# A change to a kernel

A Trainium2 kernel in raw Bass. Each change is traced through the code before it is run; then its result is given, and at the end why.

## The inputs

From the reference program:

~~~python
kernel_name = 'mk_decoder_postln_d2_seqx_r8_21abf2'
~~~

The reference program's inputs, by name, type and shape:

~~~text
x: float32 [2, 512, 128]
ctx_768: float32 [2, 77, 96]
mask_1x1xSxS2_bk0: bool [1, 1, 512, 77]
L0_attn_ln_g: float32 [128]
L0_attn_ln_b: float32 [128]
L0_attn_Wq: float32 [128, 128]
L0_attn_bq: float32 [128]
L0_attn_Wk: float32 [128, 128]
L0_attn_bk: float32 [128]
L0_attn_Wv: float32 [128, 128]
L0_attn_bv: float32 [128]
L0_attn_Wo: float32 [128, 128]
L0_attn_bo: float32 [128]
L0_xattn_ln_gamma: float32 [128]
L0_xattn_ln_beta: float32 [128]
L0_xattn_Wq: float32 [128, 1024]
L0_xattn_Wkv: float32 [96, 2048]
L0_xattn_Wo: float32 [1024, 128]
L0_xattn_bo: float32 [128]
L0_ffn_shared_w1: float32 [512, 128]
L0_ffn_shared_b1: float32 [512]
L0_ffn_shared_w2: float32 [128, 512]
L0_ffn_shared_b2: float32 [128]
L0_ffn_router_w: float32 [8, 128]
L0_ffn_router_b: float32 [8]
L0_ffn_spec_w1: float32 [8, 512, 128]
L0_ffn_spec_b1: float32 [8, 512]
L0_ffn_spec_w2: float32 [8, 128, 512]
L0_ffn_spec_b2: float32 [8, 128]
L1_attn_ln_w: float32 [128]
L1_attn_ln_b: float32 [128]
L1_attn_Wq: float32 [128, 128]
L1_attn_Wk: float32 [128, 128]
L1_attn_Wv: float32 [128, 256]
L1_attn_Wb: float32 [128, 4]
L1_attn_o_norm_w: float32 [64]
L1_attn_Wo: float32 [256, 128]
L1_xattn_Wq: float32 [128, 128]
L1_xattn_bq: float32 [128]
L1_xattn_Wk: float32 [96, 128]
L1_xattn_bk: float32 [128]
L1_xattn_Wv: float32 [96, 128]
L1_xattn_bv: float32 [128]
L1_xattn_Wo: float32 [128, 128]
L1_xattn_bo: float32 [128]
L1_xattn_ln_gamma: float32 [128]
L1_xattn_ln_beta: float32 [128]
L1_ffn_gate_w: float32 [8, 128]
L1_ffn_expert_gate: float32 [8, 352, 128]
L1_ffn_expert_up: float32 [8, 352, 128]
L1_ffn_expert_down: float32 [8, 128, 352]
L1_ffn_shared_gate: float32 [352, 128]
L1_ffn_shared_up: float32 [352, 128]
L1_ffn_shared_down: float32 [128, 352]
~~~

## The kernel

This version passes the check below. Parts that the changes do not touch are left out, as marked.

~~~python
import numpy as np
import concourse.bass as bass
from concourse import mybir
from contextlib import ExitStack
FP = mybir.dt.float32
U32 = mybir.dt.uint32
I32 = mybir.dt.int32
U8 = mybir.dt.uint8
F16 = mybir.dt.float16
ALU = mybir.AluOpType
ACT = mybir.ActivationFunctionType
AX = mybir.AxisListType
P = 128
B, S, D = 2, 512, 128
HT = S // P
NT = B * HT
CTX, CD = 77, 96
# ... lines 18 to 20 left out
NE = E + 1
# ... lines 22 to 24 left out
F1C = [(0, 128), (128, 128), (256, 96)]
GH, GK, GV = 4, 32, 64
CH = 32
NC = S // CH
NM = HT * GH
EH = 16
EP = EH * CTX
EK = (EP + P - 1) // P
# ... lines 33 to 40 left out
ROFF = {}
_o = 0
for _n, _w in ROWS:
    ROFF[_n] = (_o, _w)
    _o += _w
RTOT = _o
# ... lines 47 to 54 left out
def program(nc, a):
    ctx = ExitStack()
    with ctx:
# ... lines 58 to 61 left out
        ps = ctx.enter_context(nc.psum_tensor("ps", [P, 8, 512], FP))
        tabs = sb("tabs", [P, TTOT])
        cols = sb("cols", [P, len(COLS)])
        rows = sb("rows", [P, RTOT])
        spread = sb("spread", [CTX, EK * P])
        ctxT = sb("ctxT", [CD, B * CTX])
# ... lines 68 to 73 left out
        w1f = sb("w1f", [P, NE * F0])
# ... lines 75 to 82 left out
        we = sb("we", [P, 2, 128])
        wekv = sb("wekv", [CD, 256])
        def tab(n):
            return tabs[:, TOFF[n][0]:TOFF[n][0] + TOFF[n][1]]
# ... lines 87 to 90 left out
        ident = tab("ident")
        z = sb("z", [P, NT, D])
        xT = sb("xT", [P, B * S])
        res = sb("res", [P, NT, D])
        pre = sb("pre", [P, NT, D])
        bn6 = sb("bn6", [P, NT, 6])
        bn2 = sb("bn2", [P, NT, 2])
        rt = sb("rt", [P, 3, 64])
        arena = sb("arena", [P, ARENA])
        hid = sb("hid", [P, 2, 4, 512])
# ... lines 101 to 131 left out
        d_qk = cut(2, HT, 8, GK)
        d_r = cut(2, HT, GH, GV + GK)
        d_u = cut(2, HT, GH, GV)
        d_w = cut(2, HT, GH * GK)
        d_S = cut(NC, 2, GV)
        d_P = cut(2 * NM, CH)
        pbd = cut(2 * NM, 128)
# ... lines 139 to 144 left out
        mbd = w1f[:, 0:2 * NM * 128].rearrange("p (m j) -> p m j", j=128)
# ... lines 146 to 159 stand in the diff
        f_dn = arena[:, FD:FW].bitcast(F16).rearrange("p (s e f) -> p s e f", s=2, e=NE)
        xs, hp = [], []
# ... lines 162 to 178 left out
        def s(name):
            if name not in sems:
                sems[name] = sem(name)
            return sems[name]
        LOADS = [("x", res[:, :, :], a["x"].rearrange("(t p) d -> p t d", p=P)),
# ... lines 184 to 199 left out
                 ("spread", spread[:, :], a["spread"])]
        def need(eng, *names):
# ... lines 202 to 207 stand in the diff
            return slice(half * S, half * S + S)
        def til(half):
            return slice(half * HT, half * HT + HT)
# ... lines 211 to 233 left out
        def r_e(half):
            return sm[:, 160 + 32 * half:192 + 32 * half].rearrange("p (t e) -> p t e", e=E)
# ... lines 236 to 252 left out
        def _(pool):
# ... lines 254 to 256 left out
            def split(n):
# ... lines 258 to 263 left out
                nc.gpsimd.tensor_tensor(dst[:, 1], stage, dst[:, 0], ALU.subtract).then_inc(s("w_split"), 1)
            split(0)
            split(1)
            for t in range(NT):
                pool.wait_ge(s("b_max"), t + 1)
                nc.gpsimd.tensor_tensor(
# ... lines 270 to 272 left out
                    ALU.subtract).then_inc(s("b_sub"), 1)
# ... lines 274 to 278 left out
            nc.gpsimd.memset(inv_x[:, 0:CH * CH:CH + 1], 1.0).then_inc(s("d_zero"), 1)
            nc.gpsimd.memset(w2f[:, 0:2 * NM * 128], 0.0)
            nc.gpsimd.memset(pbd, 0.0)
            nc.gpsimd.memset(d_S[:, 0, :, :], 0.0).then_inc(s("d_zero"), 1)
            pool.wait_ge(s("d_zero"), 3)
            pool.wait_ge(s("d_pt"), 1)
            for c in range(4):
                q = slice(CH * c, CH * c + CH)
                ins = nc.gpsimd.tensor_tensor(pbd[q, :, q], d_P[q, :, :],
# ... lines 288 to 301 stand in the diff
                turn(A, half, "a_g", "a_b")
# ... lines 303 to 355 left out
            def split_x(which, half):
                use = (F, H)[which]
                turn(use, half)
                act.wait_ge(s("xT_ready"), nth(use, half))
                if which:
                    act.wait_ge(s("w_split"), 12)
                nc.scalar.activation(xs[which][:, half, 0, :], xT[:, tok(half)], ACT.Copy, scale=XS).then_inc(
                    s("x_high"), 1)
            def r_exp(which, half):
                act.wait_ge(s("r_shift"), 2 * which + half + 1)
                nc.scalar.activation(r_e(half), r_e(half), ACT.Exp).then_inc(s("r_exp"), 1)
            split_x(0, 0)
            r_exp(0, 0)
            for half in range(2):
                for e in range(NE):
# ... lines 371 to 376 left out
                    for c in range(C0 + 1):
# ... lines 378 to 384 left out
                        if c >= 1:
# ... lines 386 to 392 stand in the diff
                        turn(G, 0, "d_g", "d_b")
# ... lines 394 to 397 left out
            for half in range(2):
# ... lines 399 to 401 left out
                for t in range(HT):
                    act.wait_ge(s("d_qkv"), HT * half + t + 1)
                    nc.scalar.activation(hid[:, half, t, :], ps[:, 4 * half + t, :], ACT.Silu).then_inc(
# ... lines 405 to 408 left out
            for half in range(2):
                for w in range(3):
                    act.wait_ge(s("d_turn_ps"), 3 * half + w + 1)
                    nc.scalar.activation(d_T[:, half, w, :], ps[:, 4 * half + w, :], ACT.Copy).then_inc(
                        s("d_turn"), 1)
            act.wait_ge(s("d_ab"), 1)
# ... lines 415 to 420 stand in the diff
                for t in range(HT):
                    nc.scalar.activation(d_u[:, half, t, :, :], uw[:, t, :, 0:GV], ACT.Copy)
                    ins = nc.scalar.activation(d_w[:, half, t, :].rearrange("p (h k) -> p h k", h=GH),
                                               uw[:, t, :, GV:96], ACT.Copy)
                ins.then_inc(s("d_uw"), 1)
# ... lines 426 to 442 stand in the diff
            for i in range(NT + 2):
                if i < NT:
                    act.wait_ge(s("e_sc"), i + 1)
                    act.wait_ge(s("e_scale"), i // HT + 1)
# ... lines 447 to 463 left out
                if 2 <= i:
                    t = i - 2
# ... lines 466 to 476 stand in the diff
                act.wait_ge(s("f_h"), n + 1)
                if g >= 2:
                    act.wait_ge(s("f_y"), g - 1)
                nc.scalar.activation(hp[1][0:w, g % 2, 0, c, :], hid[0:w, g % 2, c, :], ACT.Copy).then_inc(
                    s("f_high"), 1)
            for n in range(6 * NE):
                g, c = divmod(n, 3)
                w = F1C[c][1]
                if g >= 2:
                    act.wait_ge(s("f_low"), n - 5)
                act.wait_ge(s("f_gate_ps"), n + 1)
                nc.scalar.activation(hid[0:w, g % 2, c, :], ps[0:w, 2 * (n % 2), :], ACT.Silu,
# ... lines 489 to 494 stand in the diff
            done = [0]
            def link(ins):
                done[0] += 1
                ins.then_inc(s("dve_chain"), 1)
                dve.wait_ge(s("dve_chain"), done[0])
            def bc(ap, shape):
                return ap.to_broadcast(shape)
            def inv_sqrt(v, y, w):
                link(nc.vector.tensor_scalar(w.bitcast(U32), v.bitcast(U32), 1, None,
                                             ALU.logical_shift_right))
                link(nc.vector.tensor_scalar(y.bitcast(I32), w.bitcast(I32), -1.0, MAGIC, ALU.mult, ALU.add))
                for _ in range(3):
                    link(nc.vector.tensor_tensor(w, y, y, ALU.mult))
                    link(nc.vector.scalar_tensor_tensor(w, w, -0.5, v, ALU.mult, ALU.mult))
                    link(nc.vector.scalar_tensor_tensor(y, w, 1.5, y, ALU.add, ALU.mult))
            def norm(src, dst, half):
                for t in range(HT * half, HT * half + HT):
                    ins = nc.vector.bn_stats(bn6[:, t, :], src[:, t, :])
                link(ins)
                for t in range(HT * half, HT * half + HT):
                    ins = nc.vector.bn_aggr(bn2[:, t, :], bn6[:, t, :])
                link(ins)
                v, w, y = rt[:, 0, 0:HT], rt[:, 1, 0:HT], rt[:, 2, 0:HT]
                link(nc.vector.tensor_scalar(v, bn2[:, til(half), 1], 1e-5, None, ALU.add))
                inv_sqrt(v, y, w)
                for t in range(HT):
                    ins = nc.vector.tensor_scalar(dst[:, HT * half + t, :], src[:, HT * half + t, :],
                                                  bn2[:, HT * half + t, 0:1], y[:, t:t + 1],
                                                  ALU.subtract, ALU.mult)
                return ins
            def rowb(n, k):
                return row(n).unsqueeze(1).to_broadcast([P, k, ROFF[n][1]])
            def shift(which, half, extra):
                L, Ex = r_l(half), r_e(half)
                dve.wait_ge(s("r_logit"), 2 * which + half + 1)
                lp = ps[:, 6 + half, 0:HT * E].rearrange("p (t e) -> p t e", e=E)
                if extra is None:
                    link(nc.vector.tensor_copy(L, lp))
                else:
                    link(nc.vector.tensor_tensor(L, lp, rowb(extra, HT), ALU.add))
                m = sm[:, 300:304]
                link(nc.vector.tensor_reduce(m, L, AX.X, ALU.max))
                nc.vector.tensor_tensor(Ex, L, m.unsqueeze(2).to_broadcast([P, HT, E]),
                                        ALU.subtract).then_inc(s("r_shift"), 1)
            def route(which, half, eps):
                L, Ex, m = r_l(half), r_e(half), sm[:, 300:304]
                dve.wait_ge(s("r_exp"), 2 * which + half + 1)
                link(nc.vector.tensor_reduce(m, Ex, AX.X, ALU.add))
                link(nc.vector.reciprocal(sm[:, 308:312], m))
                link(nc.vector.tensor_tensor(L, Ex, sm[:, 308:312].unsqueeze(2).to_broadcast([P, HT, E]),
                                             ALU.mult))
                top = sm[:, 320:352].rearrange("p (t e) -> p t e", e=E)
                for t in range(HT):
                    ins = nc.vector.max(top[:, t, :], L[:, t, :])
                link(ins)
                for t in range(HT):
                    ins = nc.vector.max_index(idx[:, t, :], top[:, t, :], L[:, t, :])
                link(ins)
                at = sm[:, 352:384].rearrange("p (t e) -> p t e", e=E)
                link(nc.vector.tensor_copy(at, idx[:, :, :]))
                link(nc.vector.tensor_tensor(sm[:, 312:316], top[:, :, 0], top[:, :, 1], ALU.add))
                link(nc.vector.tensor_scalar(sm[:, 312:316], sm[:, 312:316], eps, WS * HS, ALU.add, ALU.mult))
                link(nc.vector.reciprocal(sm[:, 316:320], sm[:, 312:316]))
                link(nc.vector.tensor_tensor(top[:, :, 0:2], top[:, :, 0:2],
                                             sm[:, 316:320].unsqueeze(2).to_broadcast([P, HT, 2]), ALU.mult))
                iota = tab("iota").unsqueeze(1).to_broadcast([P, HT, E])
                hit = [sm[:, 384:416].rearrange("p (t e) -> p t e", e=E),
                       sm[:, 416:448].rearrange("p (t e) -> p t e", e=E)]
                for k in range(2):
                    link(nc.vector.tensor_tensor(hit[k], iota,
                                                 at[:, :, k:k + 1].to_broadcast([P, HT, E]), ALU.is_equal))
                    link(nc.vector.tensor_tensor(hit[k], hit[k],
                                                 top[:, :, k:k + 1].to_broadcast([P, HT, E]), ALU.mult))
                nc.vector.tensor_tensor(comb[:, til(half), :], hit[0], hit[1], ALU.add).then_inc(
                    s("r_comb"), 1)
                dve.wait_ge(s("r_comb"), 2 * which + half + 1)
# ... lines 571 to 587 left out
            for half in range(2):
# ... lines 589 to 591 left out
                nc.vector.scalar_tensor_tensor(a_o[:, tok(half)], a_vs, 0.5, a_th[:, tok(half)],
                                               ALU.mult, ALU.add).then_inc(s("a_o"), 1)
# ... lines 594 to 600 left out
            for half in range(2):
                link(norm(pre, res, half))
                norm(res, z, half).then_inc(s("z_ready"), 1)
                link(nc.vector.tensor_tensor(pre[:, til(half), :], res[:, til(half), :], rowb("x_bo", HT),
                                             ALU.add))
            def low_x(which, half):
                dve.wait_ge(s("x_high"), 2 * which + half + 1)
# ... lines 608 to 613 stand in the diff
                    dve.wait_ge(s("b_sc"), i + 1)
# ... lines 615 to 632 left out
                if 2 <= i < NT + 2:
                    t = i - 2
                    dve.wait_ge(s("b_pv"), t + 1)
                    nc.vector.tensor_tensor(
                        b_o[:, t % 2, :].rearrange("p (h d) -> p h d", d=XD),
                        ps[:, 6:8, :].rearrange("p b (h d) -> p (b h) d", d=XD),
                        rs[t % 3].unsqueeze(2).to_broadcast([P, XH, XD]), ALU.mult).then_inc(s("b_o"), 1)
                if 3 <= i:
# ... lines 641 to 643 left out
                    nc.vector.tensor_tensor(pre[:, t, :], ps[:, ring(n), 0:128], pre[:, t, :],
                                            ALU.add).then_inc(s("b_yadd"), 1)
                    if t % HT == HT - 1:
                        dve.wait_ge(s("b_yadd"), t + 1)
                        half = t // HT
                        if half == 1:
# ... lines 650 to 659 stand in the diff
                    if e == 0:
                        ins = nc.vector.scalar_tensor_tensor(pre[:, t, :], y, 1.0 / (WS * HS), pre[:, t, :],
# ... lines 662 to 666 left out
            def c_low(g):
                for c in range(C0):
                    dve.wait_ge(s("c_high"), C0 * g + c + 1)
                    nc.vector.scalar_tensor_tensor(hp[0][:, g % 2, 1, c, :], hid[:, g % 2, c, :], HS,
                                                   hp[0][:, g % 2, 0, c, :], ALU.mult,
                                                   ALU.subtract).then_inc(s("c_low"), 1)
            route(0, 0, 0.0)
            def twice(half):
# ... lines 675 to 682 stand in the diff
                    if g + 1 < 2 * NE:
                        c_low(g + 1)
                    dve.wait_ge(s("c_y"), g + 1)
                    gather(0, half, e, 4 + g % 2).then_inc(s("c_acc"), 1)
# ... lines 687 to 693 stand in the diff
                    if g == NE + 2:
                        norm(res, z, 0).then_inc(s("z_ready"), 1)
# ... lines 696 to 698 left out
            norm(res, z, 1).then_inc(s("z_ready"), 1)
            twice(1)
            for half in range(2):
# ... lines 702 to 708 left out
                vv, ww, yy = rt[:, 0, 0:32], rt[:, 1, 0:32], rt[:, 2, 0:32]
# ... lines 710 to 722 left out
                nc.vector.tensor_tensor(d_P[:, NM * half:NM * half + NM, :].rearrange("p (t h) k -> p t h k", t=HT),
                                        d_qk[:, half, :, 4:8, :],
                                        b3.unsqueeze(3).to_broadcast([P, HT, GH, GK]), ALU.mult)
# ... lines 726 to 731 stand in the diff
                                ).then_inc(s("d_ab"), 1)
            dve.wait_ge(s("d_ab"), 1)
# ... lines 734 to 740 left out
            for sz in (2, 4, 8, 16):
                g, step = CH // (2 * sz), 2 * sz * (CH + 1)
# ... lines 743 to 776 left out
            ins.then_inc(s("d_ybd"), 1)
            for half in range(2):
                dve.wait_ge(s("d_mt"), half + 1)
                nc.vector.tensor_tensor(mbd[:, NM * half:NM * half + NM, :],
                                        ps[:, 4 * half:4 * half + 4, :].rearrange("p c (t j) -> p (c t) j", j=128),
                                        tab("blk_neg").unsqueeze(1).to_broadcast([P, NM, 128]),
# ... lines 783 to 789 stand in the diff
                dve.wait_ge(s("d_ws"), half + 1)
                nc.vector.tensor_tensor(d_u[:, half, :, :, :], d_u[:, half, :, :, :],
                                        ps[:, 4 * half:4 * half + 4, 0:256].rearrange("p h (t w) -> p t h w", t=HT),
                                        ALU.subtract).then_inc(s("d_u"), 1)
            for half in range(2):
# ... lines 795 to 799 left out
                vv, ww, yy = rt[:, 0, 0:16], rt[:, 1, 0:16], rt[:, 2, 0:16]
# ... lines 801 to 807 left out
                nc.vector.tensor_tensor(
                    o, o, row("d_on").unsqueeze(1).unsqueeze(1).to_broadcast([P, HT, GH, GV]),
                    ALU.mult).then_inc(s("d_on"), 1)
# ... lines 811 to 852 stand in the diff
                link(nc.vector.tensor_scalar(vv, vv, 1e-24, None, ALU.max))
                inv_sqrt(vv, yy, ww)
# ... lines 855 to 860 stand in the diff
                    dve.wait_ge(s("e_pv"), t + 1)
# ... lines 862 to 867 left out
                if 2 <= i:
                    t = i - 2
                    dve.wait_ge(s("e_y"), t + 1)
# ... lines 871 to 902 stand in the diff
                    w = F1C[c][1]
                    dve.wait_ge(s("f_silu"), n + 1)
                    dve.wait_ge(s("f_up_ps"), n + 1)
# ... lines 906 to 916 stand in the diff
            mm = nc.tensor.matmul
# ... lines 918 to 925 stand in the diff
                turn(A, half, z)
            need(pe, "wa")
            for half in range(2):
                pe.wait_ge(s("xT_ready"), nth(A, half))
                for j in range(3):
                    mm(ps[:, 3 * half + j, :], wa[:, j, :], xT[:, tok(half)], start=True, stop=True).then_inc(
                        s("a_qkv_ps"), 1)
            for half in range(2):
                pe.wait_ge(s("a_prod"), half + 1)
                mm(ps[:, 3 * half, :], tab("head8"), a_prod[:, tok(half)], start=True, stop=True).then_inc(
# ... lines 936 to 1034 left out
            def logits(which, half):
                pe.wait_ge(s("xT_ready"), nth(H if which else F, half))
                for t in range(HT):
                    ins = mm(ps[:, 6 + half, E * t:E * t + E],
                             xT[:, S * half + 128 * t:S * half + 128 * t + 128], router[:, which, :],
                             start=True, stop=True)
                ins.then_inc(s("r_logit"), 1)
# ... lines 1042 to 1068 left out
            def d_project(half):
                pe.wait_ge(s("xT_ready"), nth(G, half))
# ... lines 1071 to 1081 left out
                             start=True, stop=True)
                ins.then_inc(s("d_beta_ps"), 1)
# ... lines 1084 to 1096 stand in the diff
                    half = g // NE
# ... lines 1098 to 1109 left out
            d_betas(0)
# ... lines 1111 to 1116 stand in the diff
                    for t in range(HT):
                        src = (d_qk[:, half, t, 4:8, :], d_P[:, NM * half + GH * t:NM * half + GH * t + GH, :], d_qk[:, half, t, 0:4, :])[w]
                        ins = nc.tensor.transpose(ps[:, 4 * half + w, 128 * t:128 * t + 128], src, ident)
# ... lines 1120 to 1125 stand in the diff
                        for c in range(4):
                            n = 128 * t + CH * c
                            ins = mm(ps[CH * c:CH * c + CH, 4 * half + h, 64 * t:64 * t + 64],
# ... lines 1129 to 1136 stand in the diff
                        ins = mm(ps[:, 4 * half + t, 96 * h:96 * h + 96], ybd[:, NM * half + HT * h + t, :],
# ... lines 1138 to 1151 left out
                ins.then_inc(s("d_wT_ps"), 1)
# ... lines 1153 to 1163 stand in the diff
            d_new(0)
            for n in range(NC - 1):
                if n + 1 < NC - 1:
                    d_new(n + 1)
                if n >= 1:
# ... lines 1169 to 1178 stand in the diff
                    for t in range(HT):
                        for c in range(4):
                            n = 128 * t + CH * c
                            ins = mm(ps[CH * c:CH * c + CH, 4 * half + h, GV * t:GV * t + GV],
# ... lines 1183 to 1202 stand in the diff
                for w in range(2):
# ... lines 1204 to 1209 left out
                for t in range(HT):
                    for w in range(2):
                        ins = mm(ps[:, 4 * half + 2, 128 * t:128 * t + 128],
# ... lines 1213 to 1241 stand in the diff
                for t in range(HT):
                    ins = mm(ps[:, 2 * half + 1, 128 * t:128 * t + 128],
                             xT[:, S * half + 128 * t:S * half + 128 * t + 128], we[:, 0, :],
# ... lines 1245 to 1251 stand in the diff
                        pe.wait_ge(s("e_exp"), i)
# ... lines 1253 to 1269 left out
                if 2 <= i:
                    t = i - 2
                    pe.wait_ge(s("e_o"), t + 1)
                    nc.tensor.transpose(ps[:, 6 + t % 2, 256:384], e_o[:, t % 2, :], ident).then_inc(
# ... lines 1274 to 1284 left out
                if 2 <= i:
                    t = i - 2
                    pe.wait_ge(s("e_oT"), t + 1)
# ... lines 1288 to 1296 stand in the diff
                    pe.wait_ge(s("x_low"), 2 + half + 1)
# ... lines 1298 to 1306 left out
            def f_out(g):
                half, e = divmod(g, NE)
                pe.wait_ge(s("f_low"), 3 * (g + 1))
# ... lines 1310 to 1320 left out
            for g in range(2 * NE + 1):
                if g < 2 * NE:
# ... lines 1323 to 1328 stand in the diff
    j = p % CH
# ... lines 1330 to 1338 left out
    vm = (r[:, None] // CTX == h[None, :]) & (r[:, None] < EP)
    t["vmask"] = vm.reshape(EK, P, 144).transpose(1, 0, 2).reshape(P, EK * 144)
    tabs = np.concatenate([np.asarray(t[n], np.float32) for n, _ in TABS], 1)
    spread = (np.arange(CTX)[:, None] == r[None, :] % CTX) & (r[None, :] < EP)
    return tabs, spread.astype(np.float32)
def kernel(**inputs):
# ... lines 1345 to 1347 left out
    tabs, spread = tables()
# ... lines 1349 to 1390 left out
~~~

## The check

Each version is built for the chip and then run in the instruction-level simulator with its race detector on. The run must end, and the outputs must be finite and agree with the reference within bounds. A version can fail by a data race, a semaphore race, a deadlock, NaN or inf, wrong values, a read of memory that it has not written, or a refusal by the build. The simulator fills memory that was never written with NaN and refuses most reads of bytes that still belong to an earlier tile.

## Change 1, to the kernel above

~~~diff
--- before.py
+++ after.py
@@ -146,14 +146,19 @@
         ybd = w2f[:, 0:2 * NM * 128].rearrange("p (m j) -> p m j", j=128)
         d_T = wx[:, 0:3072].rearrange("p (b w n) -> p b w n", b=2, w=3)
         d_wT = wx[:, 3072:4096].rearrange("p (b n) -> p b n", b=2)
-        e_kT = w1f[:, 0:B * EP].rearrange("p (b n) -> p b n", b=B)
+        e_kv = z[0:CTX, :, :].rearrange("p t d -> p (t d)")[:, 0:B * 272].rearrange(
+            "p (b n) -> p b n", b=B)
+        e_k1 = xT[:, 0:B * CTX].rearrange("p (b k) -> p b k", b=B)
+        flat = hid[:, :, :, :].rearrange("p a c n -> p (a c n)")
+        e_sq = flat[0:CTX, 0:B * 128].rearrange("p (b n) -> p b n", b=B)
+        e_kT = flat[:, 0:B * EP].rearrange("p (b n) -> p b n", b=B)
+        e_p = w1f[:, 0:2 * EP].rearrange("p (a n) -> p a n", a=2)
         e_q = w1f[:, B * EP:B * EP + 1024].rearrange("p (b n) -> p b n", b=B)
         e_o = w1f[:, B * EP + 1024:B * EP + 1280].rearrange("p (b n) -> p b n", b=2)
         e_oT = w1f[:, B * EP + 1280:B * EP + 1536].rearrange("p (b n) -> p b n", b=2)
         e_vb = w2f[:, 0:B * EK * 144].rearrange("p (b k n) -> p b k n", b=B, k=EK)
-        e_kv = w1f[0:CTX, B * EP:B * EP + B * 272].rearrange("p (b n) -> p b n", b=B)
-        e_p = hid[:, :, :, :].rearrange("p a c n -> p (a c n)")[:, 0:2 * EP].rearrange("p (a n) -> p a n", a=2)
         e_pT = w2f[:, B * EK * 144:B * EK * 144 + EK * 128].rearrange("p (k n) -> p k n", k=EK)
+        VG = [(b, k, min(k + 3, EK)) for b in range(B) for k in range(0, EK, 3)]
         FD = NE * 2 * F1
         FW = FD + NE * 3 * D
         f_gu = arena[:, 0:FD].bitcast(F16).rearrange("p (s e f) -> p s e f", s=2, e=NE)
@@ -202,6 +207,8 @@
             for n in names:
                 eng.wait_ge(s("in_" + n), 16)
         A, X, F, G, EX, H = range(6)
+        def turn_bank(use, half):
+            return 4 * half + 3 if use == EX else 6 + half
         def nth(use, half):
             return 2 * use + half + 1
         def tok(half):
@@ -288,14 +295,33 @@
                                               tab("low_incl")[q, :].unsqueeze(1).to_broadcast([CH, 2 * NM, CH]),
                                               ALU.mult)
             ins.then_inc(s("d_pbd"), 1)
+            pool.wait_ge(s("e_k1"), 1)
+            pool.wait_ge(s("d_ybd"), 1)
+            pool.wait_ge(s("d_pbd"), 1)
+            for b in range(B):
+                nc.gpsimd.tensor_tensor(e_kT[:, b, :].rearrange("p (h k) -> p h k", k=CTX),
+                                        e_k1[:, b, :].unsqueeze(1).to_broadcast([P, EH, CTX]),
+                                        tab("ehead").unsqueeze(2).to_broadcast([P, EH, CTX]),
+                                        ALU.mult).then_inc(s("e_kT"), 1)
+            vm = tab("vmask").rearrange("p (k n) -> p k n", k=EK)
+            for n, (b, k0, k1) in enumerate(VG):
+                pool.wait_ge(s("e_spread"), n + 1)
+                nc.gpsimd.tensor_tensor(e_vb[:, b, k0:k1, :], e_vb[:, b, k0:k1, :], vm[:, k0:k1, :],
+                                        ALU.mult).then_inc(s("e_vb"), 1)
             for n in range(6, 12):
                 split(n)
+            for n in range(6 * NE):
+                g, c = divmod(n, 3)
+                w = F1C[c][1]
+                pool.wait_ge(s("f_high"), n + 1)
+                nc.gpsimd.tensor_tensor(hp[1][0:w, g % 2, 1, c, :], hid[0:w, g % 2, c, :],
+                                        hp[1][0:w, g % 2, 0, c, :], ALU.subtract).then_inc(s("f_low"), 1)
         @block.scalar
         def _(act):
             def turn(use, half, g=None, b=None):
                 act.wait_ge(s("turned"), nth(use, half))
                 kw = dict(scale=col(g), bias=col(b)) if g else {}
-                nc.scalar.activation(xT[:, tok(half)], ps[:, 6 + half, :], ACT.Identity, **kw).then_inc(
+                nc.scalar.activation(xT[:, tok(half)], ps[:, turn_bank(use, half), :], ACT.Identity, **kw).then_inc(
                     s("xT_ready"), 1)
             need(act, "cols")
             for half in range(2):
@@ -386,7 +412,7 @@
                             act.wait_ge(s("c_h"), C0 * g + c)
                             nc.scalar.activation(hp[0][:, g % 2, 0, c - 1, :], hid[:, g % 2, c - 1, :], ACT.Copy,
                                                  scale=HS).then_inc(s("c_high"), 1)
-                    if g == 0:
+                    if g == 3:
                         split_x(0, 1)
                         r_exp(0, 1)
                     if g == 2 * NE - 3:
@@ -415,6 +441,9 @@
             nc.scalar.activation(d_P.rearrange("p (b t) i -> p b t i", b=8),
                                  ps[:, :, 0:256].rearrange("p b (t w i) -> p b t w i", t=HT, w=2)[:, :, :, 1, :],
                                  ACT.Copy).then_inc(s("d_pt"), 1)
+            act.wait_ge(s("e_kT_ps"), 1)
+            nc.scalar.activation(e_k1, ps[:, 0, 0:B * CTX].rearrange("p (b k) -> p b k", b=B),
+                                 ACT.Copy).then_inc(s("e_k1"), 1)
             for half in range(2):
                 act.wait_ge(s("d_uw_ps"), half + 1)
                 uw = ps[:, 4 * half:4 * half + 4, 0:384].rearrange("p t (h w) -> p t h w", h=GH)
@@ -426,17 +455,19 @@
             for half in range(2):
                 act.wait_ge(s("d_wT_ps"), half + 1)
                 nc.scalar.activation(d_wT[:, half, :], ps[:, 4 * half, :], ACT.Copy).then_inc(s("d_wT"), 1)
+            for n, (b, k0, k1) in enumerate(VG):
+                act.wait_ge(s("e_vb_ps"), n + 1)
+                nc.scalar.activation(e_vb[:, b, k0:k1, :],
+                                     ps[:, 6 + n % 2, 0:144 * (k1 - k0)].rearrange("p (k n) -> p k n", n=144),
+                                     ACT.Copy).then_inc(s("e_spread"), 1)
             for half in range(2):
                 for w in range(2):
                     act.wait_ge(s("d_oT_ps"), 2 * half + w + 1)
                     nc.scalar.activation(d_T[:, half, w, :], ps[:, 4 * half + w, :], ACT.Copy).then_inc(
                         s("d_oT"), 1)
-            for b in range(B):
-                act.wait_ge(s("e_kT_ps"), b + 1)
-                nc.scalar.activation(d_wT[:, b, 0:CTX], ps[:, b, 0:CTX], ACT.Copy).then_inc(s("e_kT1"), 1)
+            act.wait_ge(s("e_kT"), 2)
             for half in range(2):
                 turn(EX, half)
-            for half in range(2):
                 act.wait_ge(s("e_q_ps"), half + 1)
                 nc.scalar.activation(e_q[:, half, :], ps[:, 2 * half, :], ACT.Identity,
                                      bias=col("e_bq")).then_inc(s("e_q"), 1)
@@ -466,11 +497,8 @@
                     act.wait_ge(s("e_oT_ps"), t + 1)
                     nc.scalar.activation(e_oT[:, t % 2, :], ps[:, 6 + t % 2, 256:384], ACT.Copy).then_inc(
                         s("e_oT"), 1)
-            for half in range(2):
-                split_x(1, half)
-            for half in range(2):
-                act.wait_ge(s("r_shift"), 2 + half + 1)
-                nc.scalar.activation(r_e(half), r_e(half), ACT.Exp).then_inc(s("r_exp"), 1)
+            split_x(1, 0)
+            r_exp(1, 0)
             def f_high(n):
                 g, c = divmod(n, 3)
                 w = F1C[c][1]
@@ -489,6 +517,9 @@
                                      scale=1.0 / (XS * WS)).then_inc(s("f_silu"), 1)
                 if n >= 1:
                     f_high(n - 1)
+                if n == 3 * 6 - 1:
+                    split_x(1, 1)
+                    r_exp(1, 1)
             f_high(6 * NE - 1)
         @block.vector
         def _(dve):
@@ -608,6 +639,11 @@
                 nc.vector.scalar_tensor_tensor(xs[which][:, half, 1, :], xT[:, tok(half)], XS,
                                                xs[which][:, half, 0, :], ALU.mult, ALU.subtract).then_inc(
                     s("x_low"), 1)
+            def to_experts(half):
+                norm(pre, res, half).then_inc(s("z_ready"), 1)
+                dve.wait_ge(s("z_ready"), nth(F, half))
+                link(nc.vector.tensor_tensor(pre[:, til(half), :], res[:, til(half), :],
+                                             rowb("f_b2", HT), ALU.add))
             rs = [sm[:, 48:64], sm[:, 448:464], sm[:, 464:480]]
             for i in range(NI):
                 if i < NT:
@@ -650,10 +686,8 @@
                             low_x(0, 0)
                             need(dve, "tabs")
                             shift(0, 0, "f_rb")
-                        norm(pre, res, half).then_inc(s("z_ready"), 1)
-                        dve.wait_ge(s("z_ready"), nth(F, half))
-                        nc.vector.tensor_tensor(pre[:, til(half), :], res[:, til(half), :],
-                                                rowb("f_b2", HT), ALU.add)
+                        else:
+                            to_experts(half)
             def gather(which, half, e, bank):
                 for t in range(HT * half, HT * half + HT):
                     y = ps[:, bank, 128 * (t % HT):128 * (t % HT) + 128]
@@ -675,8 +709,6 @@
                 nc.vector.tensor_tensor(pre[:, til(half), :], res[:, til(half), :], res[:, til(half), :],
                                         ALU.add)
             c_low(0)
-            low_x(0, 1)
-            shift(0, 1, "f_rb")
             for half in range(2):
                 for e in range(NE):
                     g = NE * half + e
@@ -687,7 +719,12 @@
                     dve.wait_ge(s("c_acc"), g + 1)
                     if e == 1:
                         join(half, 6 + half, "c_b2", half + 1)
-                    if g == 3:
+                    if g == 0:
+                        to_experts(1)
+                    if g == 2:
+                        low_x(0, 1)
+                        shift(0, 1, "f_rb")
+                    if g == 4:
                         route(0, 1, 0.0)
                     if g == NE:
                         link(norm(pre, res, 0))
@@ -726,6 +763,20 @@
                 nc.vector.tensor_tensor(d_r[:, half, :, :, GV:96], d_qk[:, half, :, 4:8, :],
                                         b3.unsqueeze(3).to_broadcast([P, HT, GH, GK]), ALU.mult).then_inc(
                     s("d_norm"), 1)
+            link(nc.vector.memset(e_kv[:, :, 256:272], 1.0))
+            dve.wait_ge(s("e_kv_ps"), 1)
+            o = ROFF["e_bk"][0]
+            nc.vector.tensor_tensor(e_kv[:, :, 0:256], ps[0:CTX, 3, :].rearrange("p (b n) -> p b n", b=B),
+                                    rows[0:CTX, o:o + 256].unsqueeze(1).to_broadcast([CTX, B, 256]),
+                                    ALU.add).then_inc(s("e_kv"), 1)
+            dve.wait_ge(s("e_kv"), 1)
+            link(nc.vector.tensor_tensor(e_sq, e_kv[:, :, 0:128], e_kv[:, :, 0:128], ALU.mult))
+            vv, ww, yy = rt[0:CTX, 0, 0:B], rt[0:CTX, 1, 0:B], rt[0:CTX, 2, 0:B]
+            link(nc.vector.tensor_reduce(vv, e_sq, AX.X, ALU.add))
+            link(nc.vector.tensor_scalar(vv, vv, 1e-24, None, ALU.max))
+            inv_sqrt(vv, yy, ww)
+            nc.vector.tensor_tensor(e_kv[:, :, 0:128], e_kv[:, :, 0:128],
+                                    yy.unsqueeze(2).to_broadcast([CTX, B, 128]), ALU.mult).then_inc(s("e_kn"), 1)
             dve.wait_ge(s("d_gram"), 2)
             nc.vector.transpose(inv_a[:, :],
                                 ps[:, :, 0:256].rearrange("p b (t w i) -> p i b t w", t=HT, w=2)[:, :, :, :, 0]
@@ -783,7 +834,7 @@
                                         ALU.mult).then_inc(s("d_mbd"), 1)
             for n in range(NC - 1):
                 dve.wait_ge(s("d_step"), n + 1)
-                nc.vector.tensor_tensor(d_S[:, n + 1, :, :], ps[:, 2 * (n % 4):2 * (n % 4) + 2, 0:GV], d_S[:, n, :, :],
+                nc.vector.tensor_tensor(d_S[:, n + 1, :, :], ps[:, 2 * (n % 3):2 * (n % 3) + 2, 0:GV], d_S[:, n, :, :],
                                         ALU.add).then_inc(s("d_state"), 1)
                 dve.wait_ge(s("d_state"), n + 1)
             for half in range(2):
@@ -811,42 +862,14 @@
             for half in range(2):
                 join(half, 4 * half + 2, "d_y", half + 1)
                 norm(pre, res, half).then_inc(s("z_ready"), 1)
-            ones = e_kv[:, :, 256:272]
-            dve.wait_ge(s("z_ready"), nth(EX, 1))
-            link(nc.vector.memset(ones, 1.0))
-            for b in range(B):
-                dve.wait_ge(s("e_kv_ps"), b + 1)
-                o = ROFF["e_bk"][0]
-                link(nc.vector.tensor_tensor(e_kv[:, b, 0:256], ps[0:CTX, 2 + b, 0:256],
-                                             rows[0:CTX, o:o + 256], ALU.add))
-                link(nc.vector.tensor_tensor(e_kT[0:CTX, b, 0:128], e_kv[:, b, 0:128], e_kv[:, b, 0:128],
-                                             ALU.mult))
-                vv, ww, yy = rt[0:CTX, 0, 0:1], rt[0:CTX, 1, 0:1], rt[0:CTX, 2, 0:1]
-                link(nc.vector.tensor_reduce(vv, e_kT[0:CTX, b, 0:128], AX.X, ALU.add))
-                link(nc.vector.tensor_scalar(vv, vv, 1e-24, None, ALU.max))
-                inv_sqrt(vv, yy, ww)
-                nc.vector.tensor_scalar(e_kv[:, b, 0:128], e_kv[:, b, 0:128], yy, None, ALU.mult).then_inc(
-                    s("e_kn"), 1)
-            for b in range(B):
-                dve.wait_ge(s("e_kT1"), b + 1)
-                nc.vector.tensor_tensor(e_kT[:, b, :].rearrange("p (h k) -> p h k", k=CTX),
-                                        d_wT[:, b, 0:CTX].unsqueeze(1).to_broadcast([P, EH, CTX]),
-                                        tab("ehead").unsqueeze(2).to_broadcast([P, EH, CTX]),
-                                        ALU.mult).then_inc(s("e_kT"), 1)
-            vm = tab("vmask").rearrange("p (k n) -> p k n", k=EK)
-            for b in range(B):
-                for g in range(4):
-                    n = 4 * b + g
-                    w = min(3, EK - 3 * g)
-                    dve.wait_ge(s("e_vb_ps"), n + 1)
-                    nc.vector.tensor_tensor(e_vb[:, b, 3 * g:3 * g + w, :],
-                                            ps[:, 4 + n % 2, 0:144 * w].rearrange("p (k n) -> p k n", k=w),
-                                            vm[:, 3 * g:3 * g + w, :], ALU.mult).then_inc(s("e_vb"), 1)
             for half in range(2):
                 dve.wait_ge(s("e_qt_ps"), half + 1)
+                nc.vector.tensor_tensor(z[:, til(half), :],
+                                        ps[:, 2 * half + 1, :].rearrange("p (t d) -> p t d", t=HT),
+                                        rowb("e_bq", HT), ALU.add).then_inc(s("e_qt"), 1)
+            dve.wait_ge(s("e_qt"), 2)
+            for half in range(2):
                 qp = z[:, til(half), :]
-                link(nc.vector.tensor_tensor(qp, ps[:, 2 * half + 1, :].rearrange("p (t d) -> p t d", t=HT),
-                                             rowb("e_bq", HT), ALU.add))
                 link(nc.vector.tensor_tensor(pre[:, til(half), :], qp, qp, ALU.mult))
                 vv, ww, yy = rt[:, 0, 0:HT], rt[:, 1, 0:HT], rt[:, 2, 0:HT]
                 link(nc.vector.tensor_reduce(vv, pre[:, til(half), :], AX.X, ALU.add))
@@ -855,6 +878,18 @@
                 nc.vector.tensor_scalar(sm[:, 256 + HT * half:260 + HT * half], yy, 8.0 ** -0.5, None,
                                         ALU.mult).then_inc(s("e_scale"), 1)
                 link(nc.vector.tensor_tensor(pre[:, til(half), :], qp, rowb("e_bo", HT), ALU.add))
+            def e_tail(half, step):
+                hs = til(half)
+                if step == 0:
+                    link(norm(pre, z, half))
+                elif step == 1:
+                    link(nc.vector.tensor_tensor(z[:, hs, :], z[:, hs, :], rowb("e_g", HT), ALU.mult))
+                    link(nc.vector.tensor_tensor(z[:, hs, :], z[:, hs, :], rowb("e_b", HT), ALU.add))
+                    link(nc.vector.tensor_tensor(pre[:, hs, :], z[:, hs, :], res[:, hs, :], ALU.add))
+                else:
+                    norm(pre, res, half).then_inc(s("z_ready"), 1)
+                    dve.wait_ge(s("z_ready"), nth(H, half))
+                    link(nc.vector.tensor_copy(pre[:, hs, :], res[:, hs, :]))
             for i in range(NT + 2):
                 if 1 <= i <= NT:
                     t = i - 1
@@ -871,32 +906,16 @@
                     nc.vector.tensor_tensor(pre[:, t, :], ps[:, 6 + t % 2, 384:512], pre[:, t, :],
                                             ALU.add).then_inc(s("e_yadd"), 1)
                     dve.wait_ge(s("e_yadd"), t + 1)
-                    if t % HT == HT - 1:
-                        half = t // HT
-                        hs = til(half)
-                        link(norm(pre, z, half))
-                        link(nc.vector.tensor_tensor(z[:, hs, :], z[:, hs, :], rowb("e_g", HT), ALU.mult))
-                        link(nc.vector.tensor_tensor(z[:, hs, :], z[:, hs, :], rowb("e_b", HT), ALU.add))
-                        link(nc.vector.tensor_tensor(pre[:, hs, :], z[:, hs, :], res[:, hs, :], ALU.add))
-                        link(norm(pre, res, half))
-                        nc.vector.tensor_copy(pre[:, hs, :], res[:, hs, :]).then_inc(s("z_ready"), 1)
-            for half in range(2):
-                low_x(1, half)
-                shift(1, half, None)
-                route(1, half, 1e-20)
+                    if HT <= i - 1 < HT + 3:
+                        e_tail(0, i - 1 - HT)
+            low_x(1, 0)
+            shift(1, 0, None)
             def f_acc(g):
                 dve.wait_ge(s("f_y"), g + 1)
                 gather(1, g // NE, g % NE, 4 + g % 2).then_inc(s("f_acc"), 1)
                 dve.wait_ge(s("f_acc"), g + 1)
-                if g % NE == NE - 1:
-                    half = g // NE
-                    norm(pre, res, half).then_inc(s("out_ready"), 1)
-            def f_low(n):
-                g, c = divmod(n, 3)
-                w = F1C[c][1]
-                dve.wait_ge(s("f_high"), n + 1)
-                nc.vector.tensor_tensor(hp[1][0:w, g % 2, 1, c, :], hid[0:w, g % 2, c, :],
-                                        hp[1][0:w, g % 2, 0, c, :], ALU.subtract).then_inc(s("f_low"), 1)
+                if g == NE or g == 2 * NE - 1:
+                    norm(pre, res, g // NE if g > NE else 0).then_inc(s("out_ready"), 1)
             for g in range(2 * NE):
                 for c in range(3):
                     n = 3 * g + c
@@ -906,11 +925,17 @@
                     nc.vector.scalar_tensor_tensor(hid[0:w, g % 2, c, :], ps[0:w, 2 * (n % 2) + 1, :],
                                                    HS / (XS * WS), hid[0:w, g % 2, c, :], ALU.mult,
                                                    ALU.mult).then_inc(s("f_h"), 1)
-                    if n >= 1:
-                        f_low(n - 1)
+                if g == 0:
+                    route(1, 0, 1e-20)
                 if g >= 1:
                     f_acc(g - 1)
-            f_low(6 * NE - 1)
+                if 1 <= g <= 3:
+                    e_tail(1, g - 1)
+                if g == 5:
+                    low_x(1, 1)
+                    shift(1, 1, None)
+                if g == 6:
+                    route(1, 1, 1e-20)
             f_acc(2 * NE - 1)
         @block.tensor
         def _(pe):
@@ -918,8 +943,8 @@
             def turn(use, half, src):
                 pe.wait_ge(s("z_ready"), nth(use, half))
                 for t in range(HT):
-                    ins = nc.tensor.transpose(ps[:, 6 + half, 128 * t:128 * t + 128], src[:, HT * half + t, :],
-                                              ident)
+                    ins = nc.tensor.transpose(ps[:, turn_bank(use, half), 128 * t:128 * t + 128],
+                                              src[:, HT * half + t, :], ident)
                 ins.then_inc(s("turned"), 1)
             need(pe, "tabs")
             for half in range(2):
@@ -1084,13 +1109,13 @@
             for g in range(2 * NE + 1):
                 if g < 2 * NE:
                     c_hidden(g)
-                if g == 0:
-                    turn(F, 1, res)
-                    logits(0, 1)
                 if g == 2 * NE:
                     d_project(0)
                 if g >= 1:
                     c_out(g - 1)
+                if g == 3:
+                    turn(F, 1, res)
+                    logits(0, 1)
                 if g == 2 * NE - 4:
                     turn(G, 0, z)
                 if g % NE == 1:
@@ -1111,6 +1136,11 @@
             turn(G, 1, z)
             d_project(1)
             d_betas(1)
+            need(pe, "wekv", "spread")
+            for b in range(B):
+                ins = mm(ps[0:CTX, 3, 256 * b:256 * b + 256], ctxT[:, CTX * b:CTX * b + CTX], wekv[:, :],
+                         start=True, stop=True)
+            ins.then_inc(s("e_kv_ps"), 1)
             for half in range(2):
                 pe.wait_ge(s("d_norm"), half + 1)
                 for w in range(3):
@@ -1120,6 +1150,8 @@
                     ins.then_inc(s("d_turn_ps"), 1)
             for half in range(2):
                 pe.wait_ge(s("d_turn"), 3 * half + 3)
+                if half == 0:
+                    pe.wait_ge(s("e_kv"), 1)
                 for h in range(GH):
                     q = slice(GK * h, GK * h + GK)
                     for t in range(HT):
@@ -1129,8 +1161,14 @@
                                      d_T[q, half, 0, n:n + CH], d_T[q, half, 1:3, n:n + CH],
                                      start=True, stop=True, tile_position=(GK * h, CH * c))
                 ins.then_inc(s("d_gram"), 1)
+            pe.wait_ge(s("e_kn"), 1)
+            pe.wait_ge(s("d_ab"), 1)
+            pe.wait_ge(s("d_pt"), 1)
+            for b in range(B):
+                ins = nc.tensor.transpose(ps[:, 0, CTX * b:CTX * b + CTX], e_kv[:, b, 0:128], ident[0:CTX, 0:CTX])
+            ins.then_inc(s("e_kT_ps"), 1)
+            pe.wait_ge(s("e_k1"), 1)
             pe.wait_ge(s("d_ybd"), 1)
-            pe.wait_ge(s("d_pt"), 1)
             for half in range(2):
                 for t in range(HT):
                     for h in range(GH):
@@ -1153,11 +1191,11 @@
             def d_new(n):
                 t, c = divmod(n, 4)
                 q = slice(CH * c, CH * c + CH)
-                if n >= 4:
-                    pe.wait_ge(s("d_state"), n - 3)
+                if n >= 3:
+                    pe.wait_ge(s("d_state"), n - 2)
                 for b in range(2):
                     for h in range(GH):
-                        mm(ps[GK * h:GK * h + GK, 2 * (n % 4) + b, 0:GV], d_qk[q, b, t, 4 + h, :],
+                        mm(ps[GK * h:GK * h + GK, 2 * (n % 3) + b, 0:GV], d_qk[q, b, t, 4 + h, :],
                            d_u[q, b, t, h, :], start=True, stop=False, tile_position=(CH * c, GK * h),
                            skip_group_check=True)
             pe.wait_ge(s("d_wT"), 2)
@@ -1169,10 +1207,19 @@
                     pe.wait_ge(s("d_state"), n)
                 t, c = divmod(n, 4)
                 for b in range(2):
-                    ins = mm(ps[:, 2 * (n % 4) + b, 0:GV], mbd[:, NM * b + HT * c + t, :], d_S[:, n, b, :],
+                    ins = mm(ps[:, 2 * (n % 3) + b, 0:GV], mbd[:, NM * b + HT * c + t, :], d_S[:, n, b, :],
                              start=False, stop=True, skip_group_check=True)
                 ins.then_inc(s("d_step"), 1)
+                if n < len(VG):
+                    e_b, k0, k1 = VG[n]
+                    if n >= 2:
+                        pe.wait_ge(s("e_spread"), n - 1)
+                    for k in range(k0, k1):
+                        ins = mm(ps[:, 6 + n % 2, 144 * (k - k0):144 * (k - k0) + 144],
+                                 spread[:, 128 * k:128 * k + 128], e_kv[:, e_b, 128:272], start=True, stop=True)
+                    ins.then_inc(s("e_vb_ps"), 1)
             pe.wait_ge(s("d_state"), NC - 1)
+            pe.wait_ge(s("e_spread"), len(VG))
             for half in range(2):
                 for h in range(GH):
                     q = slice(GK * h, GK * h + GK)
@@ -1183,20 +1230,22 @@
                                      d_wT[q, half, n:n + CH], d_S[q, 4 * t + c, half, :],
                                      start=True, stop=True, tile_position=(GK * h, CH * c))
                 ins.then_inc(s("d_ws"), 1)
-            pe.wait_ge(s("d_pbd"), 1)
             for half in range(2):
                 pe.wait_ge(s("d_u"), half + 1)
                 for h in range(GH):
                     q = slice(GK * h, GK * h + GK)
                     for t in range(HT):
-                        mm(ps[:, 4 * half + h, GV * t:GV * t + GV], pbd[:, NM * half + HT * h + t, :],
-                           d_u[:, half, t, h, :], start=True, stop=False, skip_group_check=True)
                         for c in range(4):
                             n = 128 * t + CH * c
-                            ins = mm(ps[CH * c:CH * c + CH, 4 * half + h, GV * t:GV * t + GV],
-                                     d_T[q, half, 2, n:n + CH], d_S[q, 4 * t + c, half, :],
-                                     start=False, stop=True, tile_position=(GK * h, CH * c),
-                                     skip_group_check=True)
+                            mm(ps[CH * c:CH * c + CH, 4 * half + h, GV * t:GV * t + GV],
+                               d_T[q, half, 2, n:n + CH], d_S[q, 4 * t + c, half, :],
+                               start=(t == 0), stop=False, tile_position=(GK * h, CH * c), skip_group_check=True)
+            pe.wait_ge(s("d_pbd"), 1)
+            for half in range(2):
+                for h in range(GH):
+                    for t in range(HT):
+                        ins = mm(ps[:, 4 * half + h, GV * t:GV * t + GV], pbd[:, NM * half + HT * h + t, :],
+                                 d_u[:, half, t, h, :], start=False, stop=True, skip_group_check=True)
                 ins.then_inc(s("d_o_ps"), 1)
             for half in range(2):
                 pe.wait_ge(s("d_on"), half + 1)
@@ -1213,29 +1262,9 @@
                                  d_T[:, half, w, 128 * t:128 * t + 128], wdo[:, w, :],
                                  start=(w == 0), stop=(w == 1))
                 ins.then_inc(s("d_y"), 1)
-            need(pe, "we", "wekv", "spread")
-            pe.wait_ge(s("z_ready"), nth(EX, 0))
-            for b in range(B):
-                mm(ps[0:CTX, 2 + b, 0:256], ctxT[:, CTX * b:CTX * b + CTX], wekv[:, :],
-                   start=True, stop=True).then_inc(s("e_kv_ps"), 1)
-            for b in range(B):
-                pe.wait_ge(s("e_kn"), b + 1)
-                nc.tensor.transpose(ps[:, b, 0:CTX], e_kv[:, b, 0:128], ident[0:CTX, 0:CTX]).then_inc(
-                    s("e_kT_ps"), 1)
+            need(pe, "we")
             for half in range(2):
                 turn(EX, half, res)
-            for b in range(B):
-                for g in range(4):
-                    n = 4 * b + g
-                    if n >= 2:
-                        pe.wait_ge(s("e_vb"), n - 1)
-                    for k in range(3 * g, min(3 * g + 3, EK)):
-                        ins = mm(ps[:, 4 + n % 2, 144 * (k - 3 * g):144 * (k - 3 * g) + 144],
-                                 spread[:, 128 * k:128 * k + 128], e_kv[:, b, 128:272], start=True, stop=True)
-                    ins.then_inc(s("e_vb_ps"), 1)
-            pe.wait_ge(s("e_vb"), 8)
-            pe.wait_ge(s("e_kT"), 2)
-            for half in range(2):
                 pe.wait_ge(s("xT_ready"), nth(EX, half))
                 mm(ps[:, 2 * half, :], we[:, 0, :], xT[:, tok(half)], start=True, stop=True).then_inc(
                     s("e_q_ps"), 1)
@@ -1245,7 +1274,9 @@
                              start=True, stop=True)
                 ins.then_inc(s("e_qt_ps"), 1)
             pe.wait_ge(s("e_q"), 2)
-            pe.wait_ge(s("e_scale"), 2)
+            pe.wait_ge(s("e_qt"), 2)
+            pe.wait_ge(s("e_kT"), 2)
+            pe.wait_ge(s("e_vb"), len(VG))
             for i in range(NT + 2):
                 if i < NT:
                     if i >= 1:
@@ -1288,9 +1319,8 @@
                     mm(ps[:, 6 + t % 2, 384:512], e_oT[:, t % 2, :], we[:, 1, :], start=True,
                        stop=True).then_inc(s("e_y"), 1)
             pe.wait_ge(s("e_yadd"), NT)
-            for half in range(2):
-                turn(H, half, res)
-                logits(1, half)
+            turn(H, 0, res)
+            logits(1, 0)
             def f_hidden(g):
                 half, e = divmod(g, NE)
                 if e == 0:
@@ -1323,6 +1353,9 @@
                     f_hidden(g)
                 if g >= 1:
                     f_out(g - 1)
+                if g == 5:
+                    turn(H, 1, res)
+                    logits(1, 1)
 def tables():
     p = np.arange(P)
     k = np.arange(CH)
~~~

### Trace

1. Hunks in order.
- Views: `e_kv` moves to `z[0:77]` columns 0:544, `e_k1` to `xT[:, 0:154]`, `e_sq` and `e_kT` to `hid`, `e_p` to `w1f[0:2464]`; `VG` is new.
- `turn_bank`: EX uses banks 3 and 7.
- Pool: gains `e_kT`, the vmask multiply, and all of `f_low`.
- Act: `split_x(0, 1)` at g==3; new `e_k1` and `e_spread` copies; EX turn and `e_q` share a loop; `split_x(1, 1)` at n==17.
- DVE: `to_experts`, later `low_x`/`shift`/`route`, early `e_kv` normalisation, scan ring of 3, `e_qt`, `e_tail`, `f_acc` output condition.
- PE: moved F/H turns, early `e_kv_ps` and `e_kT_ps`, scan ring of 3 with spread matmuls in banks 6 and 7, reordered `d_o` groups, new e waits.

2. Sizes. EP = 16·77 = 1232 and EK = 10, so `VG` has 4 groups per b, 8 in all. The scan has NC-1 = 15 trips, so every group is issued under `if n < len(VG)`. `e_kT` takes 2464 of hid's 4096 columns. `e_kv` takes 544 of z's 1024. Three 144-column blocks are 432 of 512 fp32 in a bank.

3. `e_kv` in `z`. Could DVE overwrite z while the G transposes still read it? DVE gets there after `d_norm` for both halves, whose data come from `d_project(1)`, and that waits `xT_ready` of (G,1), which follows `turned`. The later z write is `e_qt`, after `e_qt_ps`, which PE issues after its spread matmuls; matmuls complete in program order.

4. Bank 3 for `e_kv_ps`. It held half 0, t=3 of the qkv projection. Act reads that before its half 1 work, but the lines placing `turn(G, 1)` on Act (399 to 401) and the betas banks are left out. PE passed `xT_ready` (G,1) in `d_project(1)`. The following `d_turn_ps` uses banks 0-2 and 4-6 only. The gram matmuls reach bank 3 after `pe.wait_ge(s("e_kv"), 1)`, so DVE's read is protected.

5. Deadlock around `e_kn`. PE waits `e_kn`, `d_ab`, `d_pt` after the gram. DVE gives `e_kn` before `dve.wait_ge(s("d_gram"), 2)`, then `d_ab`; Act gives `d_pt`, then waits `e_kT_ps`. No cycle. Bank 0 is free because `d_pt` ended Act's read and `d_ab` DVE's. The uw matmuls follow `pe.wait_ge(s("e_k1"), 1)`.

6. `e_k1` in xT: PE's last reads of xT for d precede `e_kT_ps`. Act rewrites `xT` for EX after `act.wait_ge(s("e_kT"), 2)`, so Pool has finished reading. On `hid`, `e_sq` is written after DVE used the qkv activations and is reduced before `e_kn`; Pool writes `e_kT` only after `e_k1`. Where `inv_a`, `inv_x` and the output-norm scratch live is left out; the added wait on `d_ybd` fits some sharing, but the printed lines do not settle it.

7. `e_vb` over `ybd`. Act's first `e_spread` write follows `e_vb_ps` 1, which PE raises after all uw matmuls reading ybd. Pool multiplies after `e_spread` n+1, touching SBUF only, which GpSimd may do. PE waits `e_vb` 8 before the e loop.

8. Scan ring. `d_new(3)` returns to banks 0,1 and waits `d_state` 1, which is the read of n=0. `d_new(14)` waits 12, the read of n=11, 11%3 = 14%3 = 2. DVE reads with `n % 3` too. Banks 6,7: spread n=2 waits `e_spread` 1, and n=7 waits 6. The first use follows a step matmul that reads `mbd`; the wait for it is left out, though its DVE producer also ended the reads of banks 6,7. `d_ws` over banks 0-7 waits `d_state` 15 and `e_spread` 8.

9. `d_o` accumulation. In bank 4·half+h, t=0 runs c=0..3 with start=True, each clearing quadrant c of the bank. Do t=1..3, with start=False, add to stale data? Their columns' bits were cleared by t=0, so the Trainium skill's PSUM rule gives overwrite. No later start clears the bank. The pbd matmuls, all start=False, then add over bits set on every quadrant and column. Only disjoint columns share a quadrant. The old sum results.

10. EX. Half 0: transpose in bank 3, q in bank 0, qt in bank 1. Half 1: bank 7, then q in 2, qt in 3. Bank 3 was read before `xT_ready` (EX,0). Bank 2 held `d_y` of half 0, read by `join` before `z_ready` 9. PE no longer waits for `e_scale`, but Act keeps `act.wait_ge(s("e_scale"), i // HT + 1)`. PE waits `e_qt` 2, so scores cannot overwrite qt.

11. `e_tail`. For half 0, i=5 runs step 0 just after yadd t=3; i=6 and 7 run steps 1 and 2. Half 1 runs at g=1,2,3. `z_ready` becomes 11, then 12, matching nth(H,0) and nth(H,1). `pre` of half 1 is gathered only from g=9. Scratch `rt` is linked on DVE.

12. Experts c. `to_experts(1)` at g=0 gives `z_ready` 6, ahead of G's 7 at g=11. DVE at g=2 waits `x_high` 2; `c_low(3)` was already done there, so Act can end its g=3 loop. PE turns F1 after `c_out(2)`, needing only earlier lows and accumulations. Act waits `r_shift` 2, DVE gives it after `r_logit` 2 from PE. No cycle; `route(0, 1)` at g=4 precedes half 1's gather at g=9.

13. Experts f. Act n=17 does `f_high(16)` (needs `f_h` 17), then `split_x(1, 1)`. DVE at g=5 has issued `f_h` 18 and needs `f_y` 5, from `f_out(4)`, before PE's H turn. Then `low_x`, `shift`, `r_exp` follow without a circle. Half 1 hidden at g=9 waits `x_low` 4. Bank 7 is outside banks 0-5 used by f. Is Pool's `f_low` safe? It waits `f_high` n+1, which carries `f_h`; reuse is held by Act's `f_low` n-5. Splits 6-11 come before it in Pool, and Act's `split_x(1, 0)` waits `w_split` 12, with no return dependency printed.

14. Outputs: at g==9 `f_acc` norms half 0, whose last gather was g=8; at g==17 `g // NE` is 1. `out_ready` reaches 2 in the right order.

15. Weighing: no printed line yields a fault. The riskiest new accesses are the early `hid` writes by DVE and Pool, whose neighbours are partly unseen; the visible closures are `pool.wait_ge(s("e_k1"), 1)` and `pool.wait_ge(s("d_ybd"), 1)`. The riskiest arithmetic change, the `d_o` order, closes with `start=(t == 0)`. The forecast is a pass, with some risk of a race from overlays in left-out lines.

Verdict before the run: it passes the check (chance of passing: 75 in 100).

### Result

The version passed the check.

## Why change 1 passed

A near version failed with a data race:

~~~text
RaceCondition: Single-core race (core 0)
WRITE(xT) without proper synchronization with prior op READ(xT) which is Pool instruction #43, but this WRITE is only synchronized with Pool instructions through #42.
Prior Instruction I-162 :  PL TensorTensor wait:S[d_pbd]>=1 out=[dt.float32@hid_set:[[4096, 128], [1, 1232]]] in=[dt.float32@xT_set:[[1024, 128], [0, 16], [1, 77]], dt.float32@tabs_set+416:[[1880, 128], [1, 16], [0, 77]]] op=AluOpType.mult  update:S[e_kT]++1
Current Instruction I-982 : ACT Activation wait:S[turned]>=9 out=[dt.float32@xT_set:[[1024, 128], [1, 512]]] in=[dt.float32@ps_set+1536:[[4096, 128], [1, 512]], 0, 1, 0] func=ActivationFunctionType.Identity  update:S[xT_ready]++1
~~~

From that version to this one:

~~~diff
--- before.py
+++ after.py
@@ -466,4 +466,5 @@
                     nc.scalar.activation(d_T[:, half, w, :], ps[:, 4 * half + w, :], ACT.Copy).then_inc(
                         s("d_oT"), 1)
+            act.wait_ge(s("e_kT"), 2)
             for half in range(2):
                 turn(EX, half)
@@ -517,5 +518,5 @@
                 if n >= 1:
                     f_high(n - 1)
-                if n == 3 * 6:
+                if n == 3 * 6 - 1:
                     split_x(1, 1)
                     r_exp(1, 1)
@@ -1239,5 +1240,5 @@
                             mm(ps[CH * c:CH * c + CH, 4 * half + h, GV * t:GV * t + GV],
                                d_T[q, half, 2, n:n + CH], d_S[q, 4 * t + c, half, :],
-                               start=True, stop=False, tile_position=(GK * h, CH * c), skip_group_check=True)
+                               start=(t == 0), stop=False, tile_position=(GK * h, CH * c), skip_group_check=True)
             pe.wait_ge(s("d_pbd"), 1)
             for half in range(2):
~~~

The easiest place to break is the overlay of `e_k1` on `xT[:, 0:B * CTX]`. Pool now builds `e_kT` from it, while Act later overwrites `xT` in `turn(EX, half)`. Pool's reads count up `e_kT`. Act's added `act.wait_ge(s("e_kT"), 2)` requires both multiplies before that write.

The near version lacks this wait. Its message names the pair: Pool I-162 reads 77 columns of `xT`, and Act I-982 writes 512 columns after only `turned` >= 9. The rule comes from the message: the writer must be synchronised with the earlier reader.

Two other lines differ, and neither fault is shown by a run.
- With `n == 3 * 6`, Act would first need `f_gate_ps` 19. That likely comes from `f_hidden(6)`, which PE issues only after `logits(1, 1)`, which itself waits for Act. The likely result is a deadlock. At `n == 3 * 6 - 1`, count 18 comes from `f_hidden(5)`, already issued.
- With `start=True` for every t, the start at t=3 clears the quadrant's bits for columns of t=0..2. The later `pbd` matmuls would then overwrite instead of add. The PSUM skill page gives this rule; `start=(t == 0)` keeps the bits.

On a chip. No chip run of this version is shown, and a pass in the simulator leaves that open.

The trace in hindsight. The forecast was right. Step 6 decided the near version's race: it named the `xT` overlay and `act.wait_ge(s("e_kT"), 2)`. Step 9 closed the accumulation order and step 13 the n==17 split, though step 13 did not name the `f_gate_ps` 18 against 19 margin. Steps 4, 6, 8, 12 and 13 lean partly on left-out lines: the place of `turn(G, 1)` on Act and the betas banks, the places of `inv_a` and `inv_x`, the wait for `mbd`, and the bodies of `c_out` and `f_hidden`. The pass settles for the simulator the doubts left open in steps 4, 6 and 8. The closing weighing called the `hid` writes the riskiest access; the run shows the `xT` overwrite was the one that had broken.

To carry over. When an engine takes over reading a view laid over a shared buffer, check that the buffer's next writer waits for the last of those reads. When matmul groups are split into passes sharing a PSUM bank and quadrant, check that no later start clears bits that the second pass needs.
